# A change to a kernel

A Trainium2 kernel in Tile for eight cores. Each change is traced through the code before it is run; then its result is given, and at the end why.

## The inputs

From the reference program:

~~~python
kernel_name = 'mk_recurrent_d1_jaxref_r4_e20291'
~~~

The reference program's inputs, by name, type and shape, before any split over the cores:

~~~text
L0_attn_x: bfloat16 [4, 2048, 256]
L0_attn_W_in: bfloat16 [256, 264]
L0_attn_b_in: bfloat16 [264]
L0_attn_W_g: bfloat16 [264, 8]
L0_attn_b_g: bfloat16 [8]
L0_attn_W_out: bfloat16 [264, 256]
L0_attn_b_out: bfloat16 [256]
L0_ffn_wg: bfloat16 [32, 256]
L0_ffn_w1: bfloat16 [32, 256, 256]
L0_ffn_w2: bfloat16 [32, 256, 256]
L0_ffn_w3: bfloat16 [32, 256, 256]
L0_ffn_sw1: bfloat16 [256, 256]
L0_ffn_sw2: bfloat16 [256, 256]
L0_ffn_sw3: bfloat16 [256, 256]
~~~

## The kernel

This version passes the check below. Parts that the changes do not touch are left out, as marked.

~~~python
from concourse import mybir
import concourse.bass as bass
from concourse.libnrt import PhysicalAddress, logical_to_physical_core_id
from concourse.replica_groups import get_dma_mask_from_physical
BF = mybir.dt.bfloat16
F16 = mybir.dt.float16
F32 = mybir.dt.float32
U16 = mybir.dt.uint16
U32 = mybir.dt.uint32
I32 = mybir.dt.int32
OP = mybir.AluOpType
AF = mybir.ActivationFunctionType
AX = mybir.AxisListType
NT = 8
E = 32
NG = 4
W = 48
GS = E * W
GC = GS // 128
GP = GS + 16
NBD = 4
NC = NG * GC + 1
DB = NG * GS
CAP = 1280
XD = NG * GP
NW = NG * W
def input_shard_spec():
    return {"L0_attn_x": (("core_a", "core_b"), "hbm", None)}
def kernel(tc, ins, outs):
    nc = tc.nc
    V, S, P, T, SY = nc.vector, nc.scalar, nc.gpsimd, nc.tensor, nc.sync
# ... lines 32 to 35 left out
    with tc.tile_pool(name="c", bufs=1) as cp, \
         tc.tile_pool(name="k", bufs=3) as kp, \
         tc.tile_pool(name="ph", bufs=4, space=bass.MemoryType.PSUM) as php, \
         tc.tile_pool(name="po", bufs=2, space=bass.MemoryType.PSUM) as pop, \
         tc.tile_pool(name="pm", bufs=2, space=bass.MemoryType.PSUM) as pmp:
        def big(name):
            return php.tile([128, 512], F32, name=name, tag="big")
        def mid(name):
            return pmp.tile([128, 512], F32, name=name, tag="mid")
        def c(shape, dt, name):
            return cp.tile(shape, dt, name=name)
        x_sb = c([128, NT, 256], BF, "x_sb")
# ... lines 48 to 50 left out
        S.dma_start(out=wg_sb[:], in_=g("L0_ffn_wg"))
        wpc = tc.tile_pool(name="w", bufs=1)
        wp = wpc.__enter__()
        w13 = wp.tile([128, E, 2, 512], BF, name="w13")
        w2 = wp.tile([128, E, 2, 256], BF, name="w2")
        def load_experts(e0):
            for ee in range(e0, e0 + 4, 2):
                pr = slice(ee, ee + 2)
                SY.dma_start(out=w13[:, pr, :, 0:256], in_=g("L0_ffn_w1")[pr].rearrange("e (k p) h -> p (e k) h", p=128))
                SY.dma_start(out=w13[:, pr, :, 256:512], in_=g("L0_ffn_w3")[pr].rearrange("e (k p) h -> p (e k) h", p=128))
            es = slice(e0, e0 + 4)
            SY.dma_start(out=w2[:, es], in_=g("L0_ffn_w2")[es].rearrange("e (k p) h -> p (e k) h", p=128))
# ... lines 63 to 84 left out
        for e0 in range(4, E, 4):
            load_experts(e0)
        def iota(shape, pattern, dt, name, base=0, cm=0):
            t = c(shape, dt, name)
            P.iota(t[:], pattern, base=base, channel_multiplier=cm, allow_small_or_imprecise_dtypes=True)
            return t
        rp = tc.tile_pool(name="r", bufs=1)
        r = rp.__enter__()
        order = tc.manual_schedule(engines={mybir.EngineType.DVE, mybir.EngineType.PE, mybir.EngineType.Activation, mybir.EngineType.Pool})
        order.__enter__()
        io128 = iota([128, 128], [[1, 128]], F16, "io128")
        pidx = iota([128, 1], [[0, 1]], F32, "pidx", cm=1)
        ident = c([128, 128], BF, "ident")
# ... lines 98 to 110 left out
        onesf = c([128, NG * E], F32, "onesf")
        P.memset(onesf[:], 1.0)
        ovp = c([128, NG * E + 1], F32, "ovp")
        P.memset(ovp[:], 0.0)
        K2 = iota([128, NG, 2, E], [[-GS, NG], [0, 2], [-W, E]], F32, "K2", base=DB - W)
        pay = c([128, 40], F32, "pay")
# ... lines 117 to 120 left out
        ioE = c([128, GC + 1, 32], F16, "ioE")
        P.iota(ioE[:, 0:GC, :], [[128, GC], [GS, NG], [0, 8]], base=0, channel_multiplier=0, allow_small_or_imprecise_dtypes=True)
        P.memset(ioE[:, GC, :], float(DB))
        ioP = iota([128, 128, 8], [[1, 128], [0, 8]], F16, "ioP")
        tokb = iota([128, NT, 4], [[128, NT], [0, 4]], F16, "tokb", cm=1)
        tokl = iota([128, NG, 2, 4], [[0, NG], [128, 2], [0, 4]], F16, "tokl", cm=1)
        g1536 = iota([128, NT, 4], [[GS, NG], [0, 8]], F32, "g1536")
        pi_i = iota([128, 1], [[0, 1]], I32, "pi_i", cm=1)
        io16 = iota([128, 8], [[16, 8]], F16, "io16")
        io_m16 = iota([128, 8, 16], [[0, 8], [1, 16]], F16, "io_m16")
        stx = c([33, 1024], BF, "stx")
        sq = c([128, NT], F32, "sq")
        sqj = kp.tile([128, 512], BF, name="sqj", tag="ash", bufs=2)
        for t in range(NT):
            S.activation(sqj[:, 0:256], x_sb[:, t, :], AF.Square, accum_out=sq[:, t:t + 1])
        wgt = c([128, 3, 2, 33], BF, "wgt")
        V.memset(wgt[:], 0.0)
        V.memset(wgt[:, 0, :, 32:33], 1.0)
        wgf = r.tile([128, 2, 32], F32, name="wgf")
# ... lines 140 to 142 left out
        wgb = r.tile([128, 2, 32], BF, name="wgb")
# ... lines 144 to 152 left out
        xT = c([128, 2, 1024], BF, "xT")
        for h in range(2):
            for k in range(2):
                pt = big("pt")
                ptb = pt[:].bitcast(BF)
                for t in range(4):
                    T.transpose(ptb[:, 128 * t:128 * t + 128], x_sb[:, 4 * h + t, 128 * k:128 * k + 128], ident[:])
                V.tensor_copy(xT[:, k, 512 * h:512 * h + 512], ptb[:, 0:512])
        pm16 = c([128, 1], F32, "pm16")
        pd16 = c([128, 1], F32, "pd16")
        tmpi = c([128, 1], I32, "tmpi")
        V.tensor_scalar(tmpi[:, 0:1], pi_i[:], 15, None, OP.bitwise_and)
        V.tensor_copy(pm16[:], tmpi[:, 0:1])
        V.tensor_tensor(out=pd16[:], in0=pidx[:], in1=pm16[:], op=OP.subtract)
        sel16 = c([128, 128], F16, "sel16")
        V.tensor_scalar(sel16[:], io_m16[:].rearrange("p a b -> p (a b)"), pm16[:], None, OP.is_equal)
        ph1 = c([128, 1, 8], F16, "ph1")
        V.tensor_scalar(ph1[:, 0, :], io16[:], pd16[:], None, OP.is_equal)
        pl = mid("pl")
        lg = c([128, NT, E], F32, "lg")
        m8 = c([128, NT, 8], F32, "m8")
# ... lines 174 to 187 left out
        rstd = c([128, NT], F32, "rstd")
        nmr = c([128, NT], F32, "nmr")
        P.tensor_scalar(ve[:], sq[:], 1.0 / 256, 1e-5, OP.mult, OP.add)
        P.tensor_tensor(out=nmr[:], in0=mean[:], in1=mean[:], op=OP.mult)
        P.tensor_tensor(out=ve[:], in0=ve[:], in1=nmr[:], op=OP.subtract)
        P.tensor_tensor(out=rstd[:], in0=ve[:], in1=mhalf[:], op=OP.pow)
        P.tensor_tensor(out=nmr[:], in0=mean[:], in1=rstd[:], op=OP.mult)
# ... lines 195 to 197 left out
        for t in range(NT):
            if t % 3 == 2:
                P.tensor_scalar(xn[:, t, :], x_sb[:, t, :], rstd[:, t:t + 1], nmr[:, t:t + 1], OP.mult, OP.add)
            else:
                S.activation(xn[:, t, :], x_sb[:, t, :], AF.Identity, bias=nmr[:, t:t + 1], scale=rstd[:, t:t + 1])
        winT = c([128, 2, 256], BF, "winT")
        winT2 = c([8, 256], BF, "winT2")
        pwt = big("pwt")
        for ck in range(2):
# ... lines 207 to 222 left out
        P.memset(e32[:, 32:33], 1.0)
        ei = c([128, NT, 4], BF, "ei")
        V.tensor_copy(ei[:], i8[:, :, 0:4])
        oh = r.tile([128, NT, E, 4], BF, name="oh")
        V.tensor_tensor(out=oh[:], in0=ioek[:].unsqueeze(1).to_broadcast([128, NT, E, 4]),
                        in1=ei[:].unsqueeze(2).to_broadcast([128, NT, E, 4]), op=OP.is_equal)
        M2 = r.tile([128, NT, E, 2], BF, name="M2")
        V.tensor_tensor(out=M2[:], in0=oh[:, :, :, 0:2], in1=oh[:, :, :, 2:4], op=OP.add)
        M = r.tile([128, NT, E], BF, name="M")
        V.tensor_tensor(out=M[:], in0=M2[:, :, :, 0], in1=M2[:, :, :, 1], op=OP.add)
        M4 = M[:].rearrange("p (g t) e -> p g t e", t=2)
        pcnt = mid("pcnt")
        for t in range(2):
            T.matmul(pcnt[:, 0:NG * E], lhsT=ones[:], rhs=M4[:, :, t, :], start=(t == 0), stop=(t == 1))
        def prefix(dst, extra):
            dv = dst[:, 0:256].rearrange("p (g t e) -> p g t e", t=2, e=E)
            T.matmul(dst[:, 0:256], lhsT=tri[:], rhs=M[:].rearrange("p t e -> p (t e)"), start=True, stop=False)
            if extra:
                T.matmul(dst[:, 0:256], lhsT=ones16[:], rhs=baser[:].rearrange("p t e -> p (t e)"), start=False, stop=False)
            T.matmul(dv[:, :, 1, :], lhsT=ones[:], rhs=M4[:, :, 0, :], start=False, stop=True)
            return dv
        posv = prefix(big("pos"), False)
        pos2v = prefix(big("pos2"), True)
        posS = r.tile([128, NG, 2, E], F32, name="posS")
        S.activation(posS[:], posv, AF.Copy, scale=32768.0)
        bc = lambda ap: ap.unsqueeze(2).to_broadcast([128, NG, 2, E])
        cell = c([128, NG, E], F32, "cell")
        V.tensor_copy(cell[:].rearrange("p g e -> p (g e)"), pcnt[:, 0:NG * E])
        V.tensor_reduce(pay[:, 0:E], cell[:].rearrange("p g e -> p e g"), AX.X, OP.add)
        allp = c([128, 8, 40], F32, "allp")
        with tc.collective(replica_groups=[list(range(8))], shared_outs=[allp[:]], sems=1) as cc:
            (recv,) = cc.sems
            cc.remote_dma_broadcast_einops(allp[:], pay[:], remote_sem=recv, repeat="R p f -> S p R f")
            cc.wait_inc(recv, 16, acquire=[allp[:]])
        tab = c([128, 1024, 2], BF, "tab")
        for h in range(2):
            for k in range(2):
                pt = big("pt2")
# ... lines 261 to 290 left out
        SY.dma_start(out=wout2[0:8, :], in_=g("L0_attn_W_out")[256:264, :])
        for h in range(2):
            SY.dma_start(out=x_sb[:, 4 * h:4 * h + 4, :], in_=x[512 * h:512 * h + 512, :].rearrange("(n p) d -> p n d", p=128))
        d4 = r.tile([128, NT, 4], F32, name="d4")
        P.tensor_tensor(out=d4[:], in0=m8[:, :, 0:4], in1=m8[:, :, 0:1].to_broadcast([128, NT, 4]), op=OP.subtract)
        P.tensor_tensor(out=d4[:], in0=d4[:], in1=rstd[:].unsqueeze(2).to_broadcast([128, NT, 4]), op=OP.mult)
        dz = lg
        P.tensor_tensor(out=dz[:], in0=lg[:], in1=m8[:, :, 0:1].to_broadcast([128, NT, E]), op=OP.subtract)
        P.tensor_tensor(out=dz[:], in0=dz[:], in1=rstd[:].unsqueeze(2).to_broadcast([128, NT, E]), op=OP.mult)
        S.activation(d4[:], d4[:], AF.Exp)
        S.activation(dz[:], dz[:], AF.Exp)
        nb = r.tile([128, NG * E], I32, name="nb")
        s1 = r.tile([128, NG, 2, E], F32, name="s1")
        V.tensor_scalar(nb[:], cell[:].rearrange("p g e -> p (g e)"), 31.0 - W, 0.0, OP.add, OP.max)
        V.tensor_scalar(nb[:], nb[:], 0x7E0, None, OP.bitwise_and)
        V.tensor_tensor_scan(ovp[:, 1:], onesf[:], nb[:], 0.0, OP.mult, OP.add)
        D = r.tile([128, NG, 2, E], F32, name="D")
        V.tensor_tensor(out=D[:], in0=K2[:], in1=bc(ovp[:, 0:NG * E].rearrange("p (g e) -> p g e", e=E)), op=OP.add)
        V.scalar_tensor_tensor(s1[:], posv, float(W), D[:], OP.is_ge, OP.mult)
        V.tensor_tensor(out=s1[:], in0=s1[:], in1=pos2v, op=OP.add)
        s1v = s1[:].rearrange("p g t e -> p (g t) e")
        sm = r.tile([128, NT, E, 4], F32, name="sm", tag="sh")
        V.tensor_tensor(out=sm[:], in0=oh[:], in1=s1v.unsqueeze(3).to_broadcast([128, NT, E, 4]), op=OP.mult)
        slot = r.tile([128, NT, 4], I32, name="slot")
        with nc.allow_low_precision(reason="one nonzero term per sum, small integers"):
            V.tensor_reduce(slot[:], sm[:].rearrange("p t e k -> p t k e"), AX.X, OP.add)
        slf = slot[:].rearrange("p a b -> p (a b)")
        pci = r.tile([128, 2, 32], I32, name="pci")
        V.tensor_scalar(pci[:, 0, :], slf, 127, None, OP.bitwise_and)
        V.tensor_scalar(pci[:, 1, :], slf, 0x3F80, None, OP.bitwise_and)
        pc = r.tile([128, 2, 32], F16, name="pc")
        V.tensor_copy(pc[:], pci[:])
        Eb = r.tile([128, GC + 1, 32], F16, name="Eb")
        V.tensor_tensor(out=Eb[:], in0=ioE[:], in1=pc[:, 1, :].unsqueeze(1).to_broadcast([128, GC + 1, 32]), op=OP.is_equal)
        Rt0 = r.tile([128, GC + 1, 32], F16, name="Rt0", tag="sh")
        Rt = r.tile([128, GC + 1, 32], F16, name="Rt")
        V.tensor_tensor(out=Rt0[:, 0:GC], in0=Eb[:, 0:GC], in1=tokl[:].rearrange("p a b c -> p (a b c)").unsqueeze(1).to_broadcast([128, GC, 32]), op=OP.mult)
        V.tensor_tensor(out=Rt0[:, GC], in0=Eb[:, GC], in1=tokb[:].rearrange("p a b -> p (a b)"), op=OP.mult)
        PP = r.tile([128, 4, 128, 8], F16, name="PP")
        for q in range(4):
            V.tensor_tensor(out=PP[:, q], in0=ioP[:], in1=pc[:, 0, 8 * q:8 * q + 8].unsqueeze(1).to_broadcast([128, 128, 8]), op=OP.is_equal)
        gate = c([8, 1024], F32, "gate")
        u = c([8, 1024], BF, "u")
        for h in range(2):
            hs_ = slice(512 * h, 512 * h + 512)
            si = kp.tile([8, 512], BF, name="si", tag="ash", bufs=2)
# ... lines 337 to 343 left out
            S.activation(u[:, hs_], gate[:, hs_], AF.Copy, bias=0.5, scale=-0.5)
            S.activation(gate[:, hs_], gate[:, hs_], AF.Copy, bias=0.5, scale=0.5)
            S.activation(si[:], psi[0:8, :], AF.Identity, bias=bsi[:])
            P.tensor_tensor(out=u[:, hs_], in0=si[:], in1=u[:, hs_], op=OP.mult)
        hs = c([128, 2, 1024], BF, "hs")
        def shared_up(h):
            ts = slice(512 * h, 512 * h + 512)
            for hk in range(2):
                p1 = big("p1")
                p3 = big("p3")
                for k in range(2):
                    T.matmul(p1[:], lhsT=sw13[:, k, 128 * hk:128 * hk + 128], rhs=tab[:, ts, k], start=(k == 0), stop=(k == 1))
                for k in range(2):
                    T.matmul(p3[:], lhsT=sw13[:, k, 256 + 128 * hk:256 + 128 * hk + 128], rhs=tab[:, ts, k], start=(k == 0), stop=(k == 1))
                a = kp.tile([128, 512], BF, name="ash", bufs=2)
                S.activation(a[:], p1[:], AF.Silu)
                if h:
                    V.tensor_tensor(out=hs[:, hk, ts], in0=p3[:], in1=a[:], op=OP.mult)
                else:
                    S.copy(hs[:, hk, ts], p3[:])
                    P.tensor_tensor(out=hs[:, hk, ts], in0=hs[:, hk, ts], in1=a[:], op=OP.mult)
        shared_up(0)
        def lists(dst, rt):
            for q in range(32):
                gq = q // 8
                T.matmul(dst[:, gq * (GC + 1):(gq + 1) * (GC + 1)], lhsT=PP[:, gq, :, q % 8], rhs=rt[:, :, q], start=(q % 8 == 0), stop=(q % 8 == 7))
            return dst[:, 0:NG * (GC + 1)].rearrange("p (g c) -> p g c", c=GC + 1)
        pL = lists(mid("pL"), Rt0)
        T2 = r.tile([128, NC, 8], F16, name="T2")
        V.tensor_tensor(out=T2[:, 0:NC - 1, :].rearrange("p (g c) f -> p g c f", g=NG), in0=pL[:, :, 0:GC].unsqueeze(3).to_broadcast([128, NG, GC, 8]),
                        in1=ph1[:].unsqueeze(1).to_broadcast([128, NG, GC, 8]), op=OP.mult)
        ldyn = c([128, 1], F32, "ldyn")
        V.tensor_reduce(ldyn[:], pL[:, :, GC], AX.X, OP.add)
        V.tensor_scalar(T2[:, NC - 1, :], ph1[:, 0, :], ldyn[:], None, OP.mult)
        pI = mid("pI")
        T.matmul(pI[:, 0:NC * 8], lhsT=sel16[:], rhs=T2[:].rearrange("p a b -> p (a b)"), start=True, stop=True)
        idx = c([128, NC * 8 + 16], U16, "idx")
        P.memset(idx[:, NC * 8:], 0)
        V.tensor_copy(idx[:, 0:NC * 8], pI[:, 0:NC * 8])
        P.memset(stx[:], 0.0)
        P.memset(stx[32:33, :], 1.0)
        xe = c([128, XD + 144, 2], BF, "xe")
        tabu = tab[:].rearrange("p n k -> p (n k)").bitcast(U32).rearrange("p (n k) -> p n k", k=1)
        xeu = xe[:].rearrange("p n k -> p (n k)").bitcast(U32).rearrange("p (n k) -> p n k", k=1)
        for h in range(2):
            for gg in range(NG):
                o, n = h * GS // 2, GS // 2
                P.indirect_copy(xeu[:, gg * GP + o:gg * GP + o + n, :], tabu[:, 256 * gg:256 * gg + 256, :], idx[:, (gg * GS + o) // 16:(gg * GS + o + n) // 16], True)
        P.indirect_copy(xeu[:, XD:XD + 132, :], tabu, idx[:, DB // 16:DB // 16 + 9], True)
        xev = xe[:, 0:XD, :].rearrange("p (g n) k -> p g n k", g=NG)
        P.memset(xev[:, :, GS:, :], 0.0)
        shared_up(1)
        den = r.tile([128, NT], F32, name="den")
        Z = r.tile([128, NT], F32, name="Z")
        V.tensor_reduce(den[:], d4[:], AX.X, OP.add)
        V.tensor_reduce(Z[:], dz[:], AX.X, OP.add)
        V.scalar_tensor_tensor(den[:], Z[:], 1e-9, den[:], OP.mult, OP.add)
        V.reciprocal(den[:], den[:])
        w4 = r.tile([128, NT, 4], F16, name="w4")
        V.tensor_tensor(out=w4[:], in0=d4[:], in1=den[:].unsqueeze(2).to_broadcast([128, NT, 4]), op=OP.mult)
        V.tensor_tensor(out=Rt[:], in0=Eb[:], in1=w4[:].rearrange("p a b -> p (a b)").unsqueeze(1).to_broadcast([128, GC + 1, 32]), op=OP.mult)
        pW = lists(mid("pW"), Rt)
        wL = c([128, NG, GC], F16, "wL")
        V.tensor_copy(wL[:], pW[:, :, 0:GC])
        wdyn = c([128, 1], F32, "wdyn")
        V.tensor_reduce(wdyn[:], pW[:, :, GC], AX.X, OP.add)
        ltm = c([128, 8, 8], F32, "ltm")
        V.tensor_scalar(ltm[:], dlt[:], 0.0, None, OP.is_gt)
        prm = c([128, 8, 8], F32, "prm")
        V.tensor_scalar(prm[:], dlt[:], 1.0, None, OP.is_equal)
        V.tensor_tensor(out=prm[:], in0=prm[:], in1=odd[:].rearrange("p a b c -> p (a b) c"), op=OP.mult)
        msk = c([128, 2, 8], F32, "msk")
        V.tensor_copy(msk[:, 0:1, :], ltm[:, bass.ds(pid, 1), :])
        V.tensor_copy(msk[:, 1:2, :], prm[:, bass.ds(pid, 1), :])
        eo = r.tile([1, NBD, NG * E], F32, name="eo")
        V.tensor_tensor(out=eo[:], in0=jr[:].unsqueeze(2).to_broadcast([1, NBD, NG * E]),
                        in1=ovp[0:1, 1:].unsqueeze(1).to_broadcast([1, NBD, NG * E]), op=OP.is_ge)
        ef = r.tile([1, NBD], F32, name="ef")
        V.tensor_reduce(ef[:], eo[:], AX.X, OP.add)
        efi = r.tile([1, NBD], I32, name="efi")
        V.tensor_scalar(efi[:], ef[:], float(NG * E - 1), None, OP.min)
        eid = c([1, NBD], I32, "eid")
        V.tensor_scalar(eid[:], efi[:], E - 1, None, OP.bitwise_and)
        sc1 = r.tile([8, 1024], F32, name="sc1", tag="sh")
        V.tensor_tensor_scan(sc1[:], gate[:], u[:], 0.0, OP.mult, OP.add)
        V.tensor_copy(pay[0:8, 32:33], sc1[:, 1023:1024])
        pay2 = c([8, 16], F32, "pay2")
        alls = c([8, 8, 16], F32, "alls")
        V.memset(pay2[:], 0.0)
# ... lines 433 to 438 left out
        V.tensor_tensor(out=ini8[:], in0=alls[:, :, 0], in1=msk[0:8, 1, :], op=OP.mult)
        ini = c([8, 1], F32, "ini")
        V.tensor_reduce(ini[:], ini8[:], AX.X, OP.add)
        sc2 = r.tile([8, 1024], F32, name="sc2", tag="sh")
        for h in range(4):
            hs_ = slice(256 * h, 256 * h + 256)
            V.tensor_tensor_scan(sc2[:, hs_], gate[:, hs_], u[:, hs_], ini[:] if h == 0 else sc2[:, 256 * h - 1:256 * h], OP.mult, OP.add)
        S.copy(stx[0:8, :], sc2[:])
        pfx3 = r.tile([128, E, 8], F32, name="pfx3")
        V.tensor_tensor(out=pfx3[:], in0=allp[:, :, 0:E].rearrange("p r e -> p e r"), in1=msk[:, 0:1, :].to_broadcast([128, E, 8]), op=OP.mult)
        pfx = c([128, E], F32, "pfx")
        V.tensor_reduce(pfx[:], pfx3[:], AX.X, OP.add)
        pfg = r.tile([128, NG, E], F32, name="pfg")
        P.tensor_scalar(pfg[:, 0, :], pfx[:], 32768.0, -32768.0 * (CAP - 1), OP.mult, OP.add)
        P.tensor_scalar(cell[:], cell[:], 32768.0, None, OP.mult)
        for gg in range(1, NG):
            P.tensor_tensor(out=pfg[:, gg, :], in0=pfg[:, gg - 1, :], in1=cell[:, gg - 1, :], op=OP.add)
        P.tensor_tensor(out=posS[:], in0=posS[:], in1=bc(pfg[:]), op=OP.add)
        P.tensor_scalar(posS[:], posS[:], 0.0, None, OP.max)
        P.tensor_tensor(out=posS[:], in0=posS[:], in1=s1[:], op=OP.add)
        sm2 = r.tile([128, NT, E, 4], F32, name="sm2", tag="sh")
        P.tensor_tensor(out=sm2[:], in0=oh[:], in1=posS[:].rearrange("p g t e -> p (g t) e").unsqueeze(3).to_broadcast([128, NT, E, 4]), op=OP.mult)
        gs = r.tile([128, NT, 4], F32, name="gs")
        V.tensor_reduce(gs[:], sm2[:].rearrange("p t e k -> p t k e"), AX.X, OP.add)
        V.tensor_tensor(out=gs[:], in0=gs[:], in1=g1536[:], op=OP.subtract)
        gf = r.tile([128, 32], F16, name="gf")
        V.tensor_scalar(gf[:], gs[:].rearrange("p a b -> p (a b)"), float(GS), None, OP.min)
        T3 = r.tile([128, 32, 8], F16, name="T3")
        V.tensor_tensor(out=T3[:], in0=gf[:].unsqueeze(2).to_broadcast([128, 32, 8]), in1=ph1[:].to_broadcast([128, 32, 8]), op=OP.mult)
        pJ = mid("pJ")
        T.matmul(pJ[:, 0:256], lhsT=sel16[:], rhs=T3[:].rearrange("p a b -> p (a b)"), start=True, stop=True)
        gidx = c([128, 256], U16, "gidx")
        V.tensor_copy(gidx[:], pJ[:, 0:256])
        pK = mid("pK")
        for gg in range(NG):
            T.matmul(pK[0:1, 4 * gg:4 * gg + 4], lhsT=gf[:, 8 * gg + 7:8 * gg + 8], rhs=ident16[:, 124:128], start=True, stop=True)
        gl = c([1, 16], I32, "gl")
        V.tensor_copy(gl[:], pK[0:1, 0:16])
        order.__exit__(None, None, None)
        rp.__exit__(None, None, None)
        opc = tc.tile_pool(name="o", bufs=1, reuse_waits="tile")
        o_ = opc.__enter__()
        wbc = o_.tile([128, NG, GS], F16, name="wbc")
        accx = o_.tile([128, NT, 256], BF, name="accx")
        P.memset(accx[:], 0.0)
        s_sb = xT[:].rearrange("p a b -> p (a b)").rearrange("p (t d) -> p t d", d=256)
        def attn_out(t):
            ps = mid("ps")
            tsl = slice(128 * t, 128 * t + 128)
            for k in range(2):
                T.matmul(ps[:, 0:256], lhsT=tab[:, tsl, k], rhs=wc[:, k, :], start=(k == 0), stop=False)
            T.matmul(ps[:, 0:256], lhsT=stx[:, tsl], rhs=wout2[:], start=False, stop=True)
            S.copy(s_sb[:, t, :], ps[:, 0:256])
        hTd = o_.tile([128, NBD, 2, 128], BF, name="hTd")
        V.memset(hTd[:], 0.0)
        ydyn = o_.tile([128, 256], BF, name="ydyn")
        Ow = o_.tile([128, NT, 128], BF, name="Ow")
        io1024 = o_.tile([128, 1024], F16, name="io1024")
        P.iota(io1024[:], [[1, 1024]], base=0, channel_multiplier=0, allow_small_or_imprecise_dtypes=True)
        V.tensor_scalar(Ow[:].rearrange("p a b -> p (a b)"), io1024[:], ldyn[:], None, OP.is_equal)
        def act_mul(p1, p3, n, o):
            a = kp.tile([128, 2 * NW], BF, name="a")
            S.activation(a[:, 0:n], p1[:, 0:n], AF.Silu)
            return a
        def up(e):
            p1, p3 = big("p1"), big("p3")
            for m, pp in ((0, p1), (1, p3)):
                for hk in range(2):
                    o = m * 256 + hk * 128
                    for k in range(2):
                        T.matmul(pp[:, NW * hk:NW * hk + NW], lhsT=w13[:, e, k, o:o + 128], rhs=xev[:, :, W * e:W * e + W, k], start=(k == 0), stop=(k == 1))
            hT = kp.tile([128, 2, NW], BF, name="hT")
            a = kp.tile([128, 2 * NW], BF, name="a")
            S.activation(a[:], p1[:, 0:2 * NW], AF.Silu)
            V.tensor_tensor(out=hT[:].rearrange("p a b -> p (a b)"), in0=p3[:, 0:2 * NW], in1=a[:], op=OP.mult)
            return hT
        def weights(cc):
            for gg in range(NG):
                pw = mid("pw")
                for i in range(4):
                    T.matmul(pw[:, 128 * i:128 * i + 128], lhsT=wL[:, gg, 4 * cc + i:4 * cc + i + 1].to_broadcast([128, 128]), rhs=ident16[:], start=True, stop=True)
                S.copy(wbc[:, gg, 512 * cc:512 * cc + 512], pw[:])
        def down(e, hT):
            po = pop.tile([128, 512], F32, name="po")
            for dk in range(2):
                for hk in range(2):
                    T.matmul(po[:, NW * dk:NW * dk + NW], lhsT=w2[:, e, hk, 128 * dk:128 * dk + 128], rhs=hT[:, hk, :], start=(hk == 0), stop=(hk == 1))
            y1 = kp.tile([128, NW], F32, name="y1")
            S.copy(y1[:], po[:, NW:2 * NW])
            for eng, dk, src in ((V, 0, po[:, 0:NW]), (P, 1, y1[:])):
                eng.tensor_tensor(out=xev[:, :, W * e:W * e + W, dk], in0=src.rearrange("p (g n) -> p g n", g=NG),
                                  in1=wbc[:, :, W * e:W * e + W], op=OP.mult)
        def dyn_up():
# ... lines 532 to 540 left out
            a = kp.tile([128, 2 * NW], BF, name="a")
# ... lines 542 to 546 left out
        def dyn_down(regs):
            po = pop.tile([128, 512], F32, name="po")
            for b in range(NBD):
                for hk in range(2):
                    T.matmul(po[:, 0:256], lhsT=hTd[:, b, hk, :], rhs=w2[:, bass.ds(regs[b], 1), hk, :],
                             start=(b == 0 and hk == 0), stop=(b == NBD - 1 and hk == 1))
            S.activation(ydyn[:], po[:, 0:256], AF.Copy, scale=wdyn[:])
# ... lines 554 to 564 left out
        for t in range(NT):
            attn_out(t)
        opc.__exit__(None, None, None)
        wpc.__exit__(None, None, None)
        epc = tc.tile_pool(name="ev", bufs=1, reuse_waits="tile")
        ep = epc.__enter__()
        every = ep.tile([128, NT, 8, 256], BF, name="every")
        mine = ep.tile([128, NT, 256], BF, name="mine")
        G = [ep.tile([128, 1024, 2], BF, name=f"G{gg}") for gg in range(NG)]
        for t in range(NT):
# ... lines 575 to 581 left out
            g2 = ep.tile([128, 2, 128, 2], BF, name="g2", bufs=3)
            gv = G[gg][:, 512 * t2:512 * t2 + 512, :].rearrange("p (k n) d -> p k n d", k=4)
            V.tensor_tensor(out=g2[:], in0=gv[:, 0:2], in1=gv[:, 2:4], op=OP.add)
            acc = pop.tile([128, 512], F32, name="acc", tag="po")
            tsl = slice(128 * t, 128 * t + 128)
            for hk in range(2):
                T.matmul(acc[:, 0:256], lhsT=hs[:, hk, tsl], rhs=sw2[:, hk, :], start=(hk == 0), stop=False)
            T.matmul(acc[:, 0:256], lhsT=ident[:], rhs=accx[:, t, :], start=False, stop=False)
            T.matmul(acc[:, 0:256], lhsT=Ow[:, t, :], rhs=ydyn[:], start=False, stop=False)
            for k in range(2):
                for d in range(2):
                    T.matmul(acc[:, 128 * d:128 * d + 128], lhsT=g2[:, k, :, d], rhs=ident[:], start=False, stop=(k == 1 and d == 1))
            gt = kp.tile([128, 256], BF, name="gt")
            S.activation(gt[:], acc[:, 0:256], AF.Silu)
# ... lines 596 to 598 left out
        NCH = 4
        TC = NT // NCH
# ... lines 601 to 625 left out
~~~

## The check

Each version is built for the chip and then run in the instruction-level simulator with its race detector on. The run must end, and the outputs must be finite and agree with the reference within bounds. A version can fail by a data race, a semaphore race, a deadlock, NaN or inf, wrong values, a read of memory that it has not written, or a refusal by the build. The simulator fills memory that was never written with NaN and refuses most reads of bytes that still belong to an earlier tile. Tile gives a tile its slot at its first write; tiles of one tag take their slots in the order in which the code first writes them, while other ready work may be reordered; a deadlock over slots is found when the kernel is built. The race detector takes semaphore waits and drains, with what follows from them, as order. Queue order serves between TensorE's matmuls and transposes, except in the row-tile case below; on another engine it does not order a compute instruction's write after an earlier compute instruction's read, whatever the distance. It also counts as data races, when nothing orders them, two engines on one PSUM bank and 32-partition quadrant, reads included; two matmuls from different row tiles of one tiling mode into one bank and quadrant; and two Pool instructions in which different Q7 cores both read or both write the same 16 partitions, the cores being counted from each operand's start partition. A wait on an engine's compute instruction covers its earlier compute instructions. Most reads of SBUF or PSUM bytes last written under another tensor's name are refused, padding included.

## Change 1, to the kernel above

~~~diff
--- before.py
+++ after.py
@@ -88,6 +88,8 @@
             t = c(shape, dt, name)
             P.iota(t[:], pattern, base=base, channel_multiplier=cm, allow_small_or_imprecise_dtypes=True)
             return t
+        rp1 = tc.tile_pool(name="r1", bufs=1)
+        r1 = rp1.__enter__()
         rp = tc.tile_pool(name="r", bufs=1)
         r = rp.__enter__()
         order = tc.manual_schedule(engines={mybir.EngineType.DVE, mybir.EngineType.PE, mybir.EngineType.Activation, mybir.EngineType.Pool})
@@ -124,15 +126,12 @@
         ioP = iota([128, 128, 8], [[1, 128], [0, 8]], F16, "ioP")
         tokb = iota([128, NT, 4], [[128, NT], [0, 4]], F16, "tokb", cm=1)
         tokl = iota([128, NG, 2, 4], [[0, NG], [128, 2], [0, 4]], F16, "tokl", cm=1)
+        t128 = iota([128, NT], [[128, NT]], F32, "t128")
         g1536 = iota([128, NT, 4], [[GS, NG], [0, 8]], F32, "g1536")
         pi_i = iota([128, 1], [[0, 1]], I32, "pi_i", cm=1)
         io16 = iota([128, 8], [[16, 8]], F16, "io16")
         io_m16 = iota([128, 8, 16], [[0, 8], [1, 16]], F16, "io_m16")
         stx = c([33, 1024], BF, "stx")
-        sq = c([128, NT], F32, "sq")
-        sqj = kp.tile([128, 512], BF, name="sqj", tag="ash", bufs=2)
-        for t in range(NT):
-            S.activation(sqj[:, 0:256], x_sb[:, t, :], AF.Square, accum_out=sq[:, t:t + 1])
         wgt = c([128, 3, 2, 33], BF, "wgt")
         V.memset(wgt[:], 0.0)
         V.memset(wgt[:, 0, :, 32:33], 1.0)
@@ -157,7 +156,11 @@
                 ptb = pt[:].bitcast(BF)
                 for t in range(4):
                     T.transpose(ptb[:, 128 * t:128 * t + 128], x_sb[:, 4 * h + t, 128 * k:128 * k + 128], ident[:])
-                V.tensor_copy(xT[:, k, 512 * h:512 * h + 512], ptb[:, 0:512])
+                (S.copy if k else V.tensor_copy)(xT[:, k, 512 * h:512 * h + 512], ptb[:, 0:512])
+        sq = c([128, NT], F32, "sq")
+        sqj = kp.tile([128, 512], BF, name="sqj", tag="ash", bufs=2)
+        for t in range(NT):
+            S.activation(sqj[:, 0:256], x_sb[:, t, :], AF.Square, accum_out=sq[:, t:t + 1])
         pm16 = c([128, 1], F32, "pm16")
         pd16 = c([128, 1], F32, "pd16")
         tmpi = c([128, 1], I32, "tmpi")
@@ -200,6 +203,14 @@
                 P.tensor_scalar(xn[:, t, :], x_sb[:, t, :], rstd[:, t:t + 1], nmr[:, t:t + 1], OP.mult, OP.add)
             else:
                 S.activation(xn[:, t, :], x_sb[:, t, :], AF.Identity, bias=nmr[:, t:t + 1], scale=rstd[:, t:t + 1])
+        d4 = r.tile([128, NT, 4], F32, name="d4")
+        P.tensor_tensor(out=d4[:], in0=m8[:, :, 0:4], in1=m8[:, :, 0:1].to_broadcast([128, NT, 4]), op=OP.subtract)
+        P.tensor_tensor(out=d4[:], in0=d4[:], in1=rstd[:].unsqueeze(2).to_broadcast([128, NT, 4]), op=OP.mult)
+        dz = lg
+        P.tensor_tensor(out=dz[:], in0=lg[:], in1=m8[:, :, 0:1].to_broadcast([128, NT, E]), op=OP.subtract)
+        P.tensor_tensor(out=dz[:], in0=dz[:], in1=rstd[:].unsqueeze(2).to_broadcast([128, NT, E]), op=OP.mult)
+        S.activation(d4[:], d4[:], AF.Exp)
+        S.activation(dz[:], dz[:], AF.Exp)
         winT = c([128, 2, 256], BF, "winT")
         winT2 = c([8, 256], BF, "winT2")
         pwt = big("pwt")
@@ -223,7 +234,7 @@
         P.memset(e32[:, 32:33], 1.0)
         ei = c([128, NT, 4], BF, "ei")
         V.tensor_copy(ei[:], i8[:, :, 0:4])
-        oh = r.tile([128, NT, E, 4], BF, name="oh")
+        oh = r1.tile([128, NT, E, 4], BF, name="oh")
         V.tensor_tensor(out=oh[:], in0=ioek[:].unsqueeze(1).to_broadcast([128, NT, E, 4]),
                         in1=ei[:].unsqueeze(2).to_broadcast([128, NT, E, 4]), op=OP.is_equal)
         M2 = r.tile([128, NT, E, 2], BF, name="M2")
@@ -243,8 +254,6 @@
             return dv
         posv = prefix(big("pos"), False)
         pos2v = prefix(big("pos2"), True)
-        posS = r.tile([128, NG, 2, E], F32, name="posS")
-        S.activation(posS[:], posv, AF.Copy, scale=32768.0)
         bc = lambda ap: ap.unsqueeze(2).to_broadcast([128, NG, 2, E])
         cell = c([128, NG, E], F32, "cell")
         V.tensor_copy(cell[:].rearrange("p g e -> p (g e)"), pcnt[:, 0:NG * E])
@@ -254,6 +263,36 @@
             (recv,) = cc.sems
             cc.remote_dma_broadcast_einops(allp[:], pay[:], remote_sem=recv, repeat="R p f -> S p R f")
             cc.wait_inc(recv, 16, acquire=[allp[:]])
+        nb = r.tile([128, NG * E], I32, name="nb")
+        s1 = r1.tile([128, NG, 2, E], F32, name="s1")
+        V.tensor_scalar(nb[:], cell[:].rearrange("p g e -> p (g e)"), 31.0 - W, 0.0, OP.add, OP.max)
+        V.tensor_scalar(nb[:], nb[:], 0x7E0, None, OP.bitwise_and)
+        V.tensor_tensor_scan(ovp[:, 1:], onesf[:], nb[:], 0.0, OP.mult, OP.add)
+        D = r.tile([128, NG, 2, E], F32, name="D")
+        V.tensor_tensor(out=D[:], in0=K2[:], in1=bc(ovp[:, 0:NG * E].rearrange("p (g e) -> p g e", e=E)), op=OP.add)
+        V.scalar_tensor_tensor(s1[:], posv, float(W), D[:], OP.is_ge, OP.mult)
+        V.tensor_tensor(out=s1[:], in0=s1[:], in1=pos2v, op=OP.add)
+        s1v = s1[:].rearrange("p g t e -> p (g t) e")
+        sm = r1.tile([128, NT, E, 4], F32, name="sm", tag="sh")
+        V.tensor_tensor(out=sm[:], in0=oh[:], in1=s1v.unsqueeze(3).to_broadcast([128, NT, E, 4]), op=OP.mult)
+        slot = r.tile([128, NT, 4], I32, name="slot")
+        with nc.allow_low_precision(reason="one nonzero term per sum, small integers"):
+            V.tensor_reduce(slot[:], sm[:].rearrange("p t e k -> p t k e"), AX.X, OP.add)
+        slf = slot[:].rearrange("p a b -> p (a b)")
+        pci = r.tile([128, 2, 32], I32, name="pci")
+        V.tensor_scalar(pci[:, 0, :], slf, 127, None, OP.bitwise_and)
+        V.tensor_scalar(pci[:, 1, :], slf, 0x3F80, None, OP.bitwise_and)
+        pc = r.tile([128, 2, 32], F16, name="pc")
+        V.tensor_copy(pc[:], pci[:])
+        Eb = r.tile([128, GC + 1, 32], F16, name="Eb")
+        V.tensor_tensor(out=Eb[:], in0=ioE[:], in1=pc[:, 1, :].unsqueeze(1).to_broadcast([128, GC + 1, 32]), op=OP.is_equal)
+        Rt0 = r1.tile([128, GC + 1, 32], F16, name="Rt0", tag="sh")
+        Rt = r.tile([128, GC + 1, 32], F16, name="Rt")
+        V.tensor_tensor(out=Rt0[:, 0:GC], in0=Eb[:, 0:GC], in1=tokl[:].rearrange("p a b c -> p (a b c)").unsqueeze(1).to_broadcast([128, GC, 32]), op=OP.mult)
+        V.tensor_tensor(out=Rt0[:, GC], in0=Eb[:, GC], in1=tokb[:].rearrange("p a b -> p (a b)"), op=OP.mult)
+        PP = r.tile([128, 4, 128, 8], F16, name="PP")
+        for q in range(4):
+            V.tensor_tensor(out=PP[:, q], in0=ioP[:], in1=pc[:, 0, 8 * q:8 * q + 8].unsqueeze(1).to_broadcast([128, 128, 8]), op=OP.is_equal)
         tab = c([128, 1024, 2], BF, "tab")
         for h in range(2):
             for k in range(2):
@@ -291,45 +330,12 @@
         SY.dma_start(out=wout2[0:8, :], in_=g("L0_attn_W_out")[256:264, :])
         for h in range(2):
             SY.dma_start(out=x_sb[:, 4 * h:4 * h + 4, :], in_=x[512 * h:512 * h + 512, :].rearrange("(n p) d -> p n d", p=128))
-        d4 = r.tile([128, NT, 4], F32, name="d4")
-        P.tensor_tensor(out=d4[:], in0=m8[:, :, 0:4], in1=m8[:, :, 0:1].to_broadcast([128, NT, 4]), op=OP.subtract)
-        P.tensor_tensor(out=d4[:], in0=d4[:], in1=rstd[:].unsqueeze(2).to_broadcast([128, NT, 4]), op=OP.mult)
-        dz = lg
-        P.tensor_tensor(out=dz[:], in0=lg[:], in1=m8[:, :, 0:1].to_broadcast([128, NT, E]), op=OP.subtract)
-        P.tensor_tensor(out=dz[:], in0=dz[:], in1=rstd[:].unsqueeze(2).to_broadcast([128, NT, E]), op=OP.mult)
-        S.activation(d4[:], d4[:], AF.Exp)
-        S.activation(dz[:], dz[:], AF.Exp)
-        nb = r.tile([128, NG * E], I32, name="nb")
-        s1 = r.tile([128, NG, 2, E], F32, name="s1")
-        V.tensor_scalar(nb[:], cell[:].rearrange("p g e -> p (g e)"), 31.0 - W, 0.0, OP.add, OP.max)
-        V.tensor_scalar(nb[:], nb[:], 0x7E0, None, OP.bitwise_and)
-        V.tensor_tensor_scan(ovp[:, 1:], onesf[:], nb[:], 0.0, OP.mult, OP.add)
-        D = r.tile([128, NG, 2, E], F32, name="D")
-        V.tensor_tensor(out=D[:], in0=K2[:], in1=bc(ovp[:, 0:NG * E].rearrange("p (g e) -> p g e", e=E)), op=OP.add)
-        V.scalar_tensor_tensor(s1[:], posv, float(W), D[:], OP.is_ge, OP.mult)
-        V.tensor_tensor(out=s1[:], in0=s1[:], in1=pos2v, op=OP.add)
-        s1v = s1[:].rearrange("p g t e -> p (g t) e")
-        sm = r.tile([128, NT, E, 4], F32, name="sm", tag="sh")
-        V.tensor_tensor(out=sm[:], in0=oh[:], in1=s1v.unsqueeze(3).to_broadcast([128, NT, E, 4]), op=OP.mult)
-        slot = r.tile([128, NT, 4], I32, name="slot")
-        with nc.allow_low_precision(reason="one nonzero term per sum, small integers"):
-            V.tensor_reduce(slot[:], sm[:].rearrange("p t e k -> p t k e"), AX.X, OP.add)
-        slf = slot[:].rearrange("p a b -> p (a b)")
-        pci = r.tile([128, 2, 32], I32, name="pci")
-        V.tensor_scalar(pci[:, 0, :], slf, 127, None, OP.bitwise_and)
-        V.tensor_scalar(pci[:, 1, :], slf, 0x3F80, None, OP.bitwise_and)
-        pc = r.tile([128, 2, 32], F16, name="pc")
-        V.tensor_copy(pc[:], pci[:])
-        Eb = r.tile([128, GC + 1, 32], F16, name="Eb")
-        V.tensor_tensor(out=Eb[:], in0=ioE[:], in1=pc[:, 1, :].unsqueeze(1).to_broadcast([128, GC + 1, 32]), op=OP.is_equal)
-        Rt0 = r.tile([128, GC + 1, 32], F16, name="Rt0", tag="sh")
-        Rt = r.tile([128, GC + 1, 32], F16, name="Rt")
-        V.tensor_tensor(out=Rt0[:, 0:GC], in0=Eb[:, 0:GC], in1=tokl[:].rearrange("p a b c -> p (a b c)").unsqueeze(1).to_broadcast([128, GC, 32]), op=OP.mult)
-        V.tensor_tensor(out=Rt0[:, GC], in0=Eb[:, GC], in1=tokb[:].rearrange("p a b -> p (a b)"), op=OP.mult)
-        PP = r.tile([128, 4, 128, 8], F16, name="PP")
-        for q in range(4):
-            V.tensor_tensor(out=PP[:, q], in0=ioP[:], in1=pc[:, 0, 8 * q:8 * q + 8].unsqueeze(1).to_broadcast([128, 128, 8]), op=OP.is_equal)
-        gate = c([8, 1024], F32, "gate")
+        posS = r1.tile([128, NG, 2, E], F32, name="posS")
+        S.activation(posS[:], posv, AF.Copy, scale=32768.0)
+        P.memset(stx[:], 0.0)
+        P.memset(stx[32:33, :], 1.0)
+        gate_f = c([128, 1024], F32, "gate")
+        gate = gate_f[0:8, :]
         u = c([8, 1024], BF, "u")
         for h in range(2):
             hs_ = slice(512 * h, 512 * h + 512)
@@ -345,6 +351,33 @@
             S.activation(gate[:, hs_], gate[:, hs_], AF.Copy, bias=0.5, scale=0.5)
             S.activation(si[:], psi[0:8, :], AF.Identity, bias=bsi[:])
             P.tensor_tensor(out=u[:, hs_], in0=si[:], in1=u[:, hs_], op=OP.mult)
+        def lists(dst, rt):
+            for q in range(32):
+                gq = q // 8
+                T.matmul(dst[:, gq * (GC + 1):(gq + 1) * (GC + 1)], lhsT=PP[:, gq, :, q % 8], rhs=rt[:, :, q], start=(q % 8 == 0), stop=(q % 8 == 7))
+            return dst[:, 0:NG * (GC + 1)].rearrange("p (g c) -> p g c", c=GC + 1)
+        pL = lists(mid("pL"), Rt0)
+        T2 = r.tile([128, NC, 8], F16, name="T2")
+        V.tensor_tensor(out=T2[:, 0:NC - 1, :].rearrange("p (g c) f -> p g c f", g=NG), in0=pL[:, :, 0:GC].unsqueeze(3).to_broadcast([128, NG, GC, 8]),
+                        in1=ph1[:].unsqueeze(1).to_broadcast([128, NG, GC, 8]), op=OP.mult)
+        ldyn = c([128, 1], F32, "ldyn")
+        V.tensor_reduce(ldyn[:], pL[:, :, GC], AX.X, OP.add)
+        V.tensor_scalar(T2[:, NC - 1, :], ph1[:, 0, :], ldyn[:], None, OP.mult)
+        pI = mid("pI")
+        T.matmul(pI[:, 0:NC * 8], lhsT=sel16[:], rhs=T2[:].rearrange("p a b -> p (a b)"), start=True, stop=True)
+        idx = c([128, NC * 8 + 16], U16, "idx")
+        P.memset(idx[:, NC * 8:], 0)
+        V.tensor_copy(idx[:, 0:NC * 8], pI[:, 0:NC * 8])
+        xe = c([128, XD + 144, 2], BF, "xe")
+        tabu = tab[:].rearrange("p n k -> p (n k)").bitcast(U32).rearrange("p (n k) -> p n k", k=1)
+        xeu = xe[:].rearrange("p n k -> p (n k)").bitcast(U32).rearrange("p (n k) -> p n k", k=1)
+        for h in range(4):
+            for gg in range(NG):
+                o, n = h * GS // 4, GS // 4
+                P.indirect_copy(xeu[:, gg * GP + o:gg * GP + o + n, :], tabu[:, 256 * gg:256 * gg + 256, :], idx[:, (gg * GS + o) // 16:(gg * GS + o + n) // 16], True)
+        P.indirect_copy(xeu[:, XD:XD + 132, :], tabu, idx[:, DB // 16:DB // 16 + 9], True)
+        xev = xe[:, 0:XD, :].rearrange("p (g n) k -> p g n k", g=NG)
+        P.memset(xev[:, :, GS:, :], 0.0)
         hs = c([128, 2, 1024], BF, "hs")
         def shared_up(h):
             ts = slice(512 * h, 512 * h + 512)
@@ -363,36 +396,6 @@
                     S.copy(hs[:, hk, ts], p3[:])
                     P.tensor_tensor(out=hs[:, hk, ts], in0=hs[:, hk, ts], in1=a[:], op=OP.mult)
         shared_up(0)
-        def lists(dst, rt):
-            for q in range(32):
-                gq = q // 8
-                T.matmul(dst[:, gq * (GC + 1):(gq + 1) * (GC + 1)], lhsT=PP[:, gq, :, q % 8], rhs=rt[:, :, q], start=(q % 8 == 0), stop=(q % 8 == 7))
-            return dst[:, 0:NG * (GC + 1)].rearrange("p (g c) -> p g c", c=GC + 1)
-        pL = lists(mid("pL"), Rt0)
-        T2 = r.tile([128, NC, 8], F16, name="T2")
-        V.tensor_tensor(out=T2[:, 0:NC - 1, :].rearrange("p (g c) f -> p g c f", g=NG), in0=pL[:, :, 0:GC].unsqueeze(3).to_broadcast([128, NG, GC, 8]),
-                        in1=ph1[:].unsqueeze(1).to_broadcast([128, NG, GC, 8]), op=OP.mult)
-        ldyn = c([128, 1], F32, "ldyn")
-        V.tensor_reduce(ldyn[:], pL[:, :, GC], AX.X, OP.add)
-        V.tensor_scalar(T2[:, NC - 1, :], ph1[:, 0, :], ldyn[:], None, OP.mult)
-        pI = mid("pI")
-        T.matmul(pI[:, 0:NC * 8], lhsT=sel16[:], rhs=T2[:].rearrange("p a b -> p (a b)"), start=True, stop=True)
-        idx = c([128, NC * 8 + 16], U16, "idx")
-        P.memset(idx[:, NC * 8:], 0)
-        V.tensor_copy(idx[:, 0:NC * 8], pI[:, 0:NC * 8])
-        P.memset(stx[:], 0.0)
-        P.memset(stx[32:33, :], 1.0)
-        xe = c([128, XD + 144, 2], BF, "xe")
-        tabu = tab[:].rearrange("p n k -> p (n k)").bitcast(U32).rearrange("p (n k) -> p n k", k=1)
-        xeu = xe[:].rearrange("p n k -> p (n k)").bitcast(U32).rearrange("p (n k) -> p n k", k=1)
-        for h in range(2):
-            for gg in range(NG):
-                o, n = h * GS // 2, GS // 2
-                P.indirect_copy(xeu[:, gg * GP + o:gg * GP + o + n, :], tabu[:, 256 * gg:256 * gg + 256, :], idx[:, (gg * GS + o) // 16:(gg * GS + o + n) // 16], True)
-        P.indirect_copy(xeu[:, XD:XD + 132, :], tabu, idx[:, DB // 16:DB // 16 + 9], True)
-        xev = xe[:, 0:XD, :].rearrange("p (g n) k -> p g n k", g=NG)
-        P.memset(xev[:, :, GS:, :], 0.0)
-        shared_up(1)
         den = r.tile([128, NT], F32, name="den")
         Z = r.tile([128, NT], F32, name="Z")
         V.tensor_reduce(den[:], d4[:], AX.X, OP.add)
@@ -407,6 +410,9 @@
         V.tensor_copy(wL[:], pW[:, :, 0:GC])
         wdyn = c([128, 1], F32, "wdyn")
         V.tensor_reduce(wdyn[:], pW[:, :, GC], AX.X, OP.add)
+        order.__exit__(None, None, None)
+        rp.__exit__(None, None, None)
+        shared_up(1)
         ltm = c([128, 8, 8], F32, "ltm")
         V.tensor_scalar(ltm[:], dlt[:], 0.0, None, OP.is_gt)
         prm = c([128, 8, 8], F32, "prm")
@@ -415,18 +421,17 @@
         msk = c([128, 2, 8], F32, "msk")
         V.tensor_copy(msk[:, 0:1, :], ltm[:, bass.ds(pid, 1), :])
         V.tensor_copy(msk[:, 1:2, :], prm[:, bass.ds(pid, 1), :])
-        eo = r.tile([1, NBD, NG * E], F32, name="eo")
+        eo = r1.tile([1, NBD, NG * E], F32, name="eo")
         V.tensor_tensor(out=eo[:], in0=jr[:].unsqueeze(2).to_broadcast([1, NBD, NG * E]),
                         in1=ovp[0:1, 1:].unsqueeze(1).to_broadcast([1, NBD, NG * E]), op=OP.is_ge)
-        ef = r.tile([1, NBD], F32, name="ef")
+        ef = r1.tile([1, NBD], F32, name="ef")
         V.tensor_reduce(ef[:], eo[:], AX.X, OP.add)
-        efi = r.tile([1, NBD], I32, name="efi")
+        efi = r1.tile([1, NBD], I32, name="efi")
         V.tensor_scalar(efi[:], ef[:], float(NG * E - 1), None, OP.min)
         eid = c([1, NBD], I32, "eid")
         V.tensor_scalar(eid[:], efi[:], E - 1, None, OP.bitwise_and)
-        sc1 = r.tile([8, 1024], F32, name="sc1", tag="sh")
-        V.tensor_tensor_scan(sc1[:], gate[:], u[:], 0.0, OP.mult, OP.add)
-        V.tensor_copy(pay[0:8, 32:33], sc1[:, 1023:1024])
+        sc1 = r1.tile([8, 1024], F32, name="sc1", tag="sh")
+        V.tensor_tensor_scan(sc1[:], gate, u[:], 0.0, OP.mult, OP.add)
         pay2 = c([8, 16], F32, "pay2")
         alls = c([8, 8, 16], F32, "alls")
         V.memset(pay2[:], 0.0)
@@ -439,16 +444,16 @@
         V.tensor_tensor(out=ini8[:], in0=alls[:, :, 0], in1=msk[0:8, 1, :], op=OP.mult)
         ini = c([8, 1], F32, "ini")
         V.tensor_reduce(ini[:], ini8[:], AX.X, OP.add)
-        sc2 = r.tile([8, 1024], F32, name="sc2", tag="sh")
+        sc2 = r1.tile([8, 1024], F32, name="sc2", tag="sh")
         for h in range(4):
             hs_ = slice(256 * h, 256 * h + 256)
             V.tensor_tensor_scan(sc2[:, hs_], gate[:, hs_], u[:, hs_], ini[:] if h == 0 else sc2[:, 256 * h - 1:256 * h], OP.mult, OP.add)
         S.copy(stx[0:8, :], sc2[:])
-        pfx3 = r.tile([128, E, 8], F32, name="pfx3")
+        pfx3 = r1.tile([128, E, 8], F32, name="pfx3")
         V.tensor_tensor(out=pfx3[:], in0=allp[:, :, 0:E].rearrange("p r e -> p e r"), in1=msk[:, 0:1, :].to_broadcast([128, E, 8]), op=OP.mult)
         pfx = c([128, E], F32, "pfx")
         V.tensor_reduce(pfx[:], pfx3[:], AX.X, OP.add)
-        pfg = r.tile([128, NG, E], F32, name="pfg")
+        pfg = r1.tile([128, NG, E], F32, name="pfg")
         P.tensor_scalar(pfg[:, 0, :], pfx[:], 32768.0, -32768.0 * (CAP - 1), OP.mult, OP.add)
         P.tensor_scalar(cell[:], cell[:], 32768.0, None, OP.mult)
         for gg in range(1, NG):
@@ -456,14 +461,14 @@
         P.tensor_tensor(out=posS[:], in0=posS[:], in1=bc(pfg[:]), op=OP.add)
         P.tensor_scalar(posS[:], posS[:], 0.0, None, OP.max)
         P.tensor_tensor(out=posS[:], in0=posS[:], in1=s1[:], op=OP.add)
-        sm2 = r.tile([128, NT, E, 4], F32, name="sm2", tag="sh")
+        sm2 = r1.tile([128, NT, E, 4], F32, name="sm2", tag="sh")
         P.tensor_tensor(out=sm2[:], in0=oh[:], in1=posS[:].rearrange("p g t e -> p (g t) e").unsqueeze(3).to_broadcast([128, NT, E, 4]), op=OP.mult)
-        gs = r.tile([128, NT, 4], F32, name="gs")
+        gs = r1.tile([128, NT, 4], F32, name="gs")
         V.tensor_reduce(gs[:], sm2[:].rearrange("p t e k -> p t k e"), AX.X, OP.add)
         V.tensor_tensor(out=gs[:], in0=gs[:], in1=g1536[:], op=OP.subtract)
-        gf = r.tile([128, 32], F16, name="gf")
+        gf = r1.tile([128, 32], F16, name="gf")
         V.tensor_scalar(gf[:], gs[:].rearrange("p a b -> p (a b)"), float(GS), None, OP.min)
-        T3 = r.tile([128, 32, 8], F16, name="T3")
+        T3 = r1.tile([128, 32, 8], F16, name="T3")
         V.tensor_tensor(out=T3[:], in0=gf[:].unsqueeze(2).to_broadcast([128, 32, 8]), in1=ph1[:].to_broadcast([128, 32, 8]), op=OP.mult)
         pJ = mid("pJ")
         T.matmul(pJ[:, 0:256], lhsT=sel16[:], rhs=T3[:].rearrange("p a b -> p (a b)"), start=True, stop=True)
@@ -474,13 +479,10 @@
             T.matmul(pK[0:1, 4 * gg:4 * gg + 4], lhsT=gf[:, 8 * gg + 7:8 * gg + 8], rhs=ident16[:, 124:128], start=True, stop=True)
         gl = c([1, 16], I32, "gl")
         V.tensor_copy(gl[:], pK[0:1, 0:16])
-        order.__exit__(None, None, None)
-        rp.__exit__(None, None, None)
         opc = tc.tile_pool(name="o", bufs=1, reuse_waits="tile")
         o_ = opc.__enter__()
         wbc = o_.tile([128, NG, GS], F16, name="wbc")
-        accx = o_.tile([128, NT, 256], BF, name="accx")
-        P.memset(accx[:], 0.0)
+        accx = gate_f[:].bitcast(BF).rearrange("p (t d) -> p t d", d=256)
         s_sb = xT[:].rearrange("p a b -> p (a b)").rearrange("p (t d) -> p t d", d=256)
         def attn_out(t):
             ps = mid("ps")
@@ -492,10 +494,8 @@
         hTd = o_.tile([128, NBD, 2, 128], BF, name="hTd")
         V.memset(hTd[:], 0.0)
         ydyn = o_.tile([128, 256], BF, name="ydyn")
-        Ow = o_.tile([128, NT, 128], BF, name="Ow")
-        io1024 = o_.tile([128, 1024], F16, name="io1024")
-        P.iota(io1024[:], [[1, 1024]], base=0, channel_multiplier=0, allow_small_or_imprecise_dtypes=True)
-        V.tensor_scalar(Ow[:].rearrange("p a b -> p (a b)"), io1024[:], ldyn[:], None, OP.is_equal)
+        ld8 = o_.tile([128, NT], F32, name="ld8")
+        V.tensor_scalar(ld8[:], t128[:], ldyn[:], -1.0, OP.subtract, OP.mult)
         def act_mul(p1, p3, n, o):
             a = kp.tile([128, 2 * NW], BF, name="a")
             S.activation(a[:, 0:n], p1[:, 0:n], AF.Silu)
@@ -523,7 +523,7 @@
             for dk in range(2):
                 for hk in range(2):
                     T.matmul(po[:, NW * dk:NW * dk + NW], lhsT=w2[:, e, hk, 128 * dk:128 * dk + 128], rhs=hT[:, hk, :], start=(hk == 0), stop=(hk == 1))
-            y1 = kp.tile([128, NW], F32, name="y1")
+            y1 = o_.tile([128, NW], F32, name="y1", bufs=4)
             S.copy(y1[:], po[:, NW:2 * NW])
             for eng, dk, src in ((V, 0, po[:, 0:NW]), (P, 1, y1[:])):
                 eng.tensor_tensor(out=xev[:, :, W * e:W * e + W, dk], in0=src.rearrange("p (g n) -> p g n", g=NG),
@@ -565,6 +565,7 @@
         for t in range(NT):
             attn_out(t)
         opc.__exit__(None, None, None)
+        rp1.__exit__(None, None, None)
         wpc.__exit__(None, None, None)
         epc = tc.tile_pool(name="ev", bufs=1, reuse_waits="tile")
         ep = epc.__enter__()
@@ -582,12 +583,14 @@
             g2 = ep.tile([128, 2, 128, 2], BF, name="g2", bufs=3)
             gv = G[gg][:, 512 * t2:512 * t2 + 512, :].rearrange("p (k n) d -> p k n d", k=4)
             V.tensor_tensor(out=g2[:], in0=gv[:, 0:2], in1=gv[:, 2:4], op=OP.add)
+            Ow = ep.tile([128, 128], BF, name="Ow", bufs=3)
+            V.tensor_scalar(Ow[:], io128[:], ld8[:, t:t + 1], None, OP.is_equal)
             acc = pop.tile([128, 512], F32, name="acc", tag="po")
             tsl = slice(128 * t, 128 * t + 128)
             for hk in range(2):
                 T.matmul(acc[:, 0:256], lhsT=hs[:, hk, tsl], rhs=sw2[:, hk, :], start=(hk == 0), stop=False)
             T.matmul(acc[:, 0:256], lhsT=ident[:], rhs=accx[:, t, :], start=False, stop=False)
-            T.matmul(acc[:, 0:256], lhsT=Ow[:, t, :], rhs=ydyn[:], start=False, stop=False)
+            T.matmul(acc[:, 0:256], lhsT=Ow[:], rhs=ydyn[:], start=False, stop=False)
             for k in range(2):
                 for d in range(2):
                     T.matmul(acc[:, 128 * d:128 * d + 128], lhsT=g2[:, k, :, d], rhs=ident[:], start=False, stop=(k == 1 and d == 1))
~~~

### Trace

1. Hunks in order.
 - Pool r1 opens under r.
 - t128 [128,8] F32 is added; sq/sqj move below the xT transposes; xT copies with k=1 go to ScalarE.
 - d4/dz move up before winT.
 - oh goes to r1.
 - posS moves below the tab code; the slot/Eb/Rt0/PP block moves up before tab.
 - The stx memsets move up; gate becomes rows 0:8 of gate_f [128,1024].
 - lists/pL/pI/idx and the gathers move before shared_up(0), in quarters instead of halves.
 - order and r close before shared_up(1).
 - eo, ef, efi, sc1, sc2, pfx3, pfg, sm2, gs, gf and T3 go to r1; the copy into pay[0:8,32:33] goes.
 - accx becomes a bf16 view of gate_f and loses its memset; ld8 replaces Ow and io1024.
 - y1 moves to o_ with bufs=4; r1 closes after opc; Ow is built per t in ep.

2. Do pools still nest? Entry is w, r1, r; r exits, o_ enters and exits, then `rp1.__exit__`, then `wpc.__exit__`. That is LIFO. The printed r tiles still used late (oh, s1, posS, the "sh" tiles) are all in r1. d4, Eb, Rt, PP, T2, den, Z, w4 have their last printed use before `rp.__exit__`. The definition of ini8 is left out. Nothing printed uses r after its exit.

3. Space. The r1 tiles are oh 2048, sh 4096, s1 1024, posS 1024, eo 2048, pfx3 1024, pfg 512, T3 512 and small ones, about 12.5 KiB. o_ falls from 23040 B to about 15.7 KB. r keeps PP 8192 and about 7 KB more. So r1 plus the larger of r and o_ is near the old r. Growth is small; the full total cannot be formed.

4. Does holding pos longer starve "big" (4 slots)? posS, the ScalarE reader of pos, now follows the tab block, with four pt2 tiles between. In the old order s1 on VectorE also read posv and pos2v after that block, so both slots were already held across it. Now pos2 is released at `in1=pos2v` before tab, so only pos is held. Slots come from a free pool; three remain for pt2. shared_up(0) needs p1, p3 twice, after posS. No cycle arises there.

5. Queue orders under manual_schedule. VectorE: s1, slot, pc, Eb, Rt0, PP, T2, idx. TensorE: the pL matmuls read PP and Rt0, both earlier on VectorE; pI reads T2; idx reads pI. Pool: u, the idx pad, the gathers on idx and tab, then the hs products. ScalarE's si and a share "ash" with two slots; a of hk=0 is freed by the Pool product, which waits only for gathers whose inputs are earlier. No engine waits on its own later instruction in the printed lines.

6. "sh" with one slot: first writes are sm, Rt0, sc1, sc2, sm2, as before. sm is freed by the slot reduce ahead of Rt0; Rt0 by the pL matmuls; sc1 by its reads; sc2 by `S.copy(stx[0:8, :], sc2[:])`. sc1 precedes sc2 through ini, so this closes.

7. Early dz overwrites lg. m8 must hold raw maxima first, and i8 raw indices. The m8/i8 lines lie in an omitted part, apparently between the m8 allocation and rstd. i8 is printed only at `V.tensor_copy(ei[:], i8[:, :, 0:4])`, and no printed raw read of lg follows dz. rstd is produced on Pool before d4.

8. Gather quarters: n=384, h=0..3, o=0, 384, 768, 1152. For gg=0, h=0 the idx columns are 0:24; gg=1, h=2: (1536+768)/16=144 to 168; gg=3, h=3: 360 to 384. The destination ends at 3*1552+1536=6192, where the pad begins, so the memset of `xev[:, :, GS:, :]` is disjoint. All start at partition 0, so the cores keep their own partitions.

9. Ow. Old: 128t+j == ldyn. New: ld8 = (128t - ldyn)*(-1) = ldyn - 128t, and `io128 == ld8[:, t]`. For t=0, j=ldyn; t=3, j=ldyn-384; t=7, j=ldyn-896. These are small integers, exact in F32 and F16. The scalar is a [128,1] F32 operand, legal on VectorE. One [128,128] bf16 tile per t with three slots feeds one matmul. ld8 and ydyn are read after the o_ exit, but the printed ep tiles (every 32768, mine 4096, G 16384, g2 3072, Ow 768: 57088 B) fit within w's 98304, below r1 and o_. Closed on the printed tiles.

10. xT through `S.copy`: ScalarE reads bf16 PSUM at aligned starts, which the Trainium skill allows for reads. One bank has one reader after its transposes. sq still precedes the x_sb reload, whose DMA Tile orders after the reads.

11. accx. 1024 F32 is 2048 bf16, which is 8 x 256, so the shape is right and the tensor name is the same. `P.memset(accx[:], 0.0)` is gone. gate writes only partitions 0:8, while `rhs=accx[:, t, :]` reads all 128. Who writes rows 8..127? No printed line does. The candidates are the unchanged omitted lines, among them the expert driver before the attn_out loop and the head of the last loop. Without a writer there the old matmul would add only zeros. Those lines are left out and decide this point; if they only accumulate, NaN follows. If they overwrite all of accx, the write comes after the scans have read gate, in the same tile, so Tile orders it.

12. The dropped pay[0:8,32:33] copy: its only printed reader is the earlier broadcast. The pay2 fill is left out; sc1 itself still exists for it.

13. Weighing. The deadlock, slot, index and pool questions close on printed lines. The riskiest access is `rhs=accx[:, t, :]` without the memset, and its closing writer is not printed. A view sized exactly for accx fits data that omitted code writes whole, but this is not shown. Nothing printed establishes a certain failure, so the forecast is a pass with clear doubt; next would be NaN from the unwritten rows.

Verdict before the run: it passes the check (chance of passing: 58 in 100).

### Result

The version read memory that it had not written, or went out of bounds.

~~~text
concourse.bass_interp.WorkerFailure: Worker process crashed during simulation: 1 (exit code 1), 2 (exit code 1), 3 (exit code 1), 4 (exit code 1), 5 (exit code 1), 6 (exit code 1), 7 (exit code 1), 8 (exit code 1)
Worker 1 raised RuntimeError: Attempt to read data for sbuf tensor gate_538 (id: 93) accessed memory that's partially uninitialized
(The other workers' errors are in this exception's `raised`, and on stderr.)
~~~

## Trying a fix

Step 11 found this: `gate_538` is likely the tile behind `gate_f`. Only its rows 0:8 have writers in sight, while the view `accx` spans rows 0 to 127. The repair zeroes the whole view after the scans; zeroing earlier would leave gate data in rows 0:8.

~~~diff
--- before.py
+++ after.py
@@ -484,4 +484,5 @@
         wbc = o_.tile([128, NG, GS], F16, name="wbc")
         accx = gate_f[:].bitcast(BF).rearrange("p (t d) -> p t d", d=256)
+        P.memset(accx[:], 0.0)
         s_sb = xT[:].rearrange("p a b -> p (a b)").rearrange("p (t d) -> p t d", d=256)
         def attn_out(t):
~~~

The memset covers 8 x 256 bf16 on all 128 partitions, exactly the bytes of `gate_f`, and takes no space. Tile orders it after both scans that read `gate` and before every later use of `accx`, so the old start value returns. The new wait of Pool on the scans closes no cycle in the printed lines. The crash may have hidden a race or wrong value elsewhere in this large move, which keeps some doubt. Chance of passing: 77 in 100.

The patched version passed the check.

The pass confirms that the missing zeros in `accx` were the fault, and the patch cures it, though the patched version was not run on a chip. It gives up one part of the change, the dropped memset, and makes Pool wait for the scans' reads of `gate`; the shared tile stays. The same memset on VectorE at that place is another mend, not tried. The only printed tile named "gate" is `gate_f`, and the pass bears the tie to `gate_538` out. The message does not name the line that read: the printed reader of all 128 rows is the `ident` matmul, but a read in the left-out lines may have come first.

## Why change 1 failed

The rule that decides is the check's: most reads of memory that the version has not written are refused. Before the change, a separate `accx` tile, zeroed whole, protected these lines.

A chip would be harmed (not run). Without the memset, the `ident` matmul adds whatever rows 8 to 127 held, and in rows 0 to 7 the float32 gate bits read as bf16, wherever left-out code has not overwritten them.

The trace in hindsight. Step 11 reached the right line and then left it open; step 13 misjudged it. Step 11 found no printed writer of rows 8 to 127, yet step 13 took "A view sized exactly for accx" as a sign that left-out code writes it whole. Size says nothing about writers. The passing kernel zeroed `accx` first, which a full overwrite would not need. With no printed replacement, that pointed to dependence on zeros.

Step 11 also named "NaN follows" as the failure, and step 13 repeated it. The check refused the read first, so a refused read of unwritten memory was the failure to name. Step 11 also missed that rows 0 to 7 would carry stale gate values even without that refusal.

Step 3 gives o_ as "about 15.7 KB". `wbc` 12288, `hTd` 2048, `ydyn` 512, `ld8` 32 and four `y1` slots of 768 make 17952 bytes. The trace's figure fits one `y1` slot. The conclusion that o_ shrinks from 23040 stands.

To carry over. When a zeroed buffer becomes a view of a tile written on only some partitions, compare the writer's rows with every reader's rows. Treat a dropped memset as needed until every byte that is read is shown to be written first with the right value.
